# First block's inner pairs of fields 0 to 3 moved from the Vector engine to GpSimd, between that block's embedding gathers

A Trainium2 kernel in raw Bass, reviewed for correctness before it was run.

## The reference

~~~python
import numpy as np
import jax
import jax.numpy as jnp
def _softmax(x, axis=-1):
    return jax.nn.softmax(x, axis=axis)
def _gelu(x):
    return jax.nn.gelu(x, approximate=True)
def _silu(x):
    return jax.nn.silu(x)
def _sigmoid(x):
    return jax.nn.sigmoid(x)
def _layernorm(x, axis=-1, eps=1e-05):
    m = jnp.mean(x, axis=axis, keepdims=True)
    v = jnp.var(x, axis=axis, keepdims=True)
    return (x - m) / jnp.sqrt(v + eps)
def _scatter_add(tgt, idx, src, axis=0):
    return tgt.at[idx].add(src)
def _segment_sum(src, seg, n):
    return jax.ops.segment_sum(src, seg, n)
kernel_name = 'mk_dlrm_tower_d1_rec_r8_be876a'
def setup_inputs(seed: int=0):
    np.random.seed(seed)
    _w = jnp.asarray
    def _rec_inputs():
        import jax
        import jax.numpy as jnp
        _tk = jax.random.key(seed)
        dense_ctx = jax.random.normal(jax.random.fold_in(_tk, 190), (2048, 16), jnp.float32)
        ids = jnp.stack([jax.random.randint(jax.random.fold_in(_tk, 200 + f), (2048,), 0, v, jnp.int32) for f, v in enumerate([1000, 1250, 1000, 12500, 1000, 1250, 1250, 12500, 1000, 12500, 12500, 12500, 1250, 1250, 12500, 1250])], axis=1)
        tbl_0 = 0.05 * jax.random.normal(jax.random.fold_in(_tk, 500 + 0), (1000, 256), jnp.float32)
        tbl_1 = 0.05 * jax.random.normal(jax.random.fold_in(_tk, 500 + 1), (1250, 256), jnp.float32)
        tbl_2 = 0.05 * jax.random.normal(jax.random.fold_in(_tk, 500 + 2), (1000, 256), jnp.float32)
        tbl_3 = 0.05 * jax.random.normal(jax.random.fold_in(_tk, 500 + 3), (12500, 256), jnp.float32)
        tbl_4 = 0.05 * jax.random.normal(jax.random.fold_in(_tk, 500 + 4), (1000, 256), jnp.float32)
        tbl_5 = 0.05 * jax.random.normal(jax.random.fold_in(_tk, 500 + 5), (1250, 256), jnp.float32)
        tbl_6 = 0.05 * jax.random.normal(jax.random.fold_in(_tk, 500 + 6), (1250, 256), jnp.float32)
        tbl_7 = 0.05 * jax.random.normal(jax.random.fold_in(_tk, 500 + 7), (12500, 256), jnp.float32)
        tbl_8 = 0.05 * jax.random.normal(jax.random.fold_in(_tk, 500 + 8), (1000, 256), jnp.float32)
        tbl_9 = 0.05 * jax.random.normal(jax.random.fold_in(_tk, 500 + 9), (12500, 256), jnp.float32)
        tbl_10 = 0.05 * jax.random.normal(jax.random.fold_in(_tk, 500 + 10), (12500, 256), jnp.float32)
        tbl_11 = 0.05 * jax.random.normal(jax.random.fold_in(_tk, 500 + 11), (12500, 256), jnp.float32)
        tbl_12 = 0.05 * jax.random.normal(jax.random.fold_in(_tk, 500 + 12), (1250, 256), jnp.float32)
        tbl_13 = 0.05 * jax.random.normal(jax.random.fold_in(_tk, 500 + 13), (1250, 256), jnp.float32)
        tbl_14 = 0.05 * jax.random.normal(jax.random.fold_in(_tk, 500 + 14), (12500, 256), jnp.float32)
        tbl_15 = 0.05 * jax.random.normal(jax.random.fold_in(_tk, 500 + 15), (1250, 256), jnp.float32)
        _rk = jax.random.fold_in(_tk, 7)
        W_top1 = 0.125 * jax.random.normal(jax.random.fold_in(_tk, 801), (64, 512), jnp.float32)
        W_top2 = 0.0441942 * jax.random.normal(jax.random.fold_in(_tk, 802), (512, 256), jnp.float32)
        W_top3 = 0.0625 * jax.random.normal(jax.random.fold_in(_tk, 803), (256, 1), jnp.float32)
        b_top1 = jnp.zeros((512,), jnp.float32)
        b_top2 = jnp.zeros((256,), jnp.float32)
        return (dense_ctx, ids, tbl_0, tbl_1, tbl_2, tbl_3, tbl_4, tbl_5, tbl_6, tbl_7, tbl_8, tbl_9, tbl_10, tbl_11, tbl_12, tbl_13, tbl_14, tbl_15, W_top1, b_top1, W_top2, b_top2, W_top3)
    dense_ctx, ids, tbl_0, tbl_1, tbl_2, tbl_3, tbl_4, tbl_5, tbl_6, tbl_7, tbl_8, tbl_9, tbl_10, tbl_11, tbl_12, tbl_13, tbl_14, tbl_15, W_top1, b_top1, W_top2, b_top2, W_top3 = _rec_inputs()
    def _L0_rec_setup():
        import jax, jax.numpy as jnp
        import numpy as np
        B, F, E = (512, 16, 256)
        N_LAYERS = 3
        key = jax.random.key(seed)
        k1, k2, k3 = jax.random.split(key, 3)
        x = jax.random.normal(k1, (B, F, E), dtype=jnp.float32)
        Ws = jax.random.normal(k2, (N_LAYERS, F, F * F), dtype=jnp.float32) * 0.05
        bs = jax.random.normal(k3, (N_LAYERS, F), dtype=jnp.float32) * 0.05
        return {'x': x, 'Ws': Ws, 'bs': bs}
    _L0_rec_all = _L0_rec_setup()
    _L0_rec_in = {k: v for k, v in _L0_rec_all.items() if k in ('Ws', 'bs')}
    del _L0_rec_all
    return {'dense_ctx': dense_ctx, 'ids': ids, 'tbl_0': tbl_0, 'tbl_1': tbl_1, 'tbl_2': tbl_2, 'tbl_3': tbl_3, 'tbl_4': tbl_4, 'tbl_5': tbl_5, 'tbl_6': tbl_6, 'tbl_7': tbl_7, 'tbl_8': tbl_8, 'tbl_9': tbl_9, 'tbl_10': tbl_10, 'tbl_11': tbl_11, 'tbl_12': tbl_12, 'tbl_13': tbl_13, 'tbl_14': tbl_14, 'tbl_15': tbl_15, 'W_top1': W_top1, 'b_top1': b_top1, 'W_top2': W_top2, 'b_top2': b_top2, 'W_top3': W_top3, 'L0_rec_Ws': _L0_rec_in['Ws'], 'L0_rec_bs': _L0_rec_in['bs']}
def reference(dense_ctx, ids, tbl_0, tbl_1, tbl_2, tbl_3, tbl_4, tbl_5, tbl_6, tbl_7, tbl_8, tbl_9, tbl_10, tbl_11, tbl_12, tbl_13, tbl_14, tbl_15, W_top1, b_top1, W_top2, b_top2, W_top3, L0_rec_Ws, L0_rec_bs):
    import jax
    import jax.numpy as jnp
    def _L0_rec_ref(x, Ws, bs):
        import jax, jax.numpy as jnp
        import numpy as np
        B, F, E = (512, 16, 256)
        N_LAYERS = 3
        B_, F_, E_ = x.shape
        n_layers = Ws.shape[0]
        xk = x
        outs = []
        for i in range(n_layers):
            z = jnp.einsum('bfe,bge->bfge', x, xk).reshape(B_, F_ * F_, E_)
            z = jnp.swapaxes(z, 1, 2)
            z = jnp.einsum('bcl,oc->bol', z, Ws[i]) + bs[i][None, :, None]
            z = jax.nn.relu(z)
            z = jnp.sum(z, axis=-1)
            outs.append(z)
            xk = jnp.broadcast_to(z[:, :, None], (B_, F_, E_))
        return jnp.concatenate(outs, axis=1)
    e = jnp.stack([tbl_0[ids[:, 0]], tbl_1[ids[:, 1]], tbl_2[ids[:, 2]], tbl_3[ids[:, 3]], tbl_4[ids[:, 4]], tbl_5[ids[:, 5]], tbl_6[ids[:, 6]], tbl_7[ids[:, 7]], tbl_8[ids[:, 8]], tbl_9[ids[:, 9]], tbl_10[ids[:, 10]], tbl_11[ids[:, 11]], tbl_12[ids[:, 12]], tbl_13[ids[:, 13]], tbl_14[ids[:, 14]], tbl_15[ids[:, 15]]], axis=1)
    z = _L0_rec_ref(e, L0_rec_Ws, L0_rec_bs)
    z = z.reshape(z.shape[0], -1)
    h = jnp.concatenate([z, dense_ctx], axis=1)
    h = jnp.maximum(h @ W_top1 + b_top1, 0.0)
    h = jnp.maximum(h @ W_top2 + b_top2, 0.0)
    y = h @ W_top3
    return y
_drawn_inputs = setup_inputs
def setup_inputs(seed=0):
    import zlib
    import numpy as np
    out = dict(_drawn_inputs(seed))
    spreads = {'b_top1': (0.0, 2.0), 'b_top2': (0.0, 2.0)}
    factors = {'dense_ctx': 8.0}
    for name, (base, spread) in spreads.items():
        noise = np.random.default_rng([zlib.crc32(name.encode()), seed]).standard_normal(out[name].shape)
        drawn = base * np.exp(spread * noise) if base else spread * noise
        out[name] = jnp.asarray(drawn.astype(out[name].dtype))
    for name, factor in factors.items():
        out[name] = (out[name] * factor).astype(out[name].dtype)
    return out
~~~

## The kernel before

This version passed the check below.

Parts that the change does not touch are left out, as marked.

~~~python
from contextlib import ExitStack
import numpy as np
import concourse.bass as bass
from concourse import mybir
F32 = mybir.dt.float32
I32 = mybir.dt.int32
U32 = mybir.dt.uint32
ALU = mybir.AluOpType
ACT = mybir.ActivationFunctionType
P = 128
NF = 16
E = 256
HALVES = 2
NL = 3
NQ = 4
QF = NF // NQ
GROUPS = 4
GR = P // GROUPS
BANK = 512
BLOCK = QF * QF * P
UNITS = ((1, 0), (2, 0), (2, 1), (3, 0), (3, 1), (3, 2))
NU = len(UNITS)
PARTS = ("u0", "u1", "u2", "sq", "u3", "u4", "u5", "i0", "i1")
PAIRS = (("u0", "u1"), ("u2", "sq"), ("u3", "u4"), ("u5",), ("i0", "i1"))
LAST_PARTS = ("u0", "u1", "u2", "sq", "u3", "i0", "u4", "i1", "u5")
LAST_PAIRS = (("u0", "u1"), ("u2", "sq"), ("u3", "u4"), ("i0", "i1"), ("u5",))
NPARTS, NPAIRS = len(PARTS), len(PAIRS)
TILES = NQ * HALVES
TBANK = {(0, 0): 2, (0, 1): 2, (1, 0): 2, (1, 1): 0, (2, 0): 1, (2, 1): 2, (3, 0): 0, (3, 1): 1}
TFORMER = {(0, 0): (2, 1), (0, 1): (0, 0), (1, 0): (0, 1), (1, 1): (3, 0),
           (2, 0): (3, 1), (2, 1): (1, 0), (3, 0): (1, 1), (3, 1): (2, 0)}
FIRST_TBANK = TBANK | {(0, 0): 0, (0, 1): 1}
FIRST_TFORMER = {(1, 1): (0, 0), (2, 0): (0, 1), (2, 1): (1, 0), (3, 0): (1, 1), (3, 1): (2, 0)}
FIRST_READ = (1, 0)
WARM = {"first": 28, "second": 22, "last": 14, "tail": 10, "end": 8}
PROD_RING = 3
INTRA = 6
VECTOR_INNER = (1,)
PIECES = 2
OP = NF // PIECES
SLICES = 4
TURN = ("feat", "mlp_a", "mlp_b", "yt", "mlp_c")
MLP_SLOTS = ("mlp_a", "mlp_b", "mlp_c")
MLP_GROUP = 4
MLP_STEPS = 7
TAIL_GROUPS = (3, 1)
LAST_OP = 4
TAIL_MOVERS = (("scalar",) * 6 + ("vector",),
               ("scalar", "vector", "scalar", "vector", "scalar", "vector", "scalar"))
VECTOR_SUMS = {(2, 1): 4, (2, 2): 8, (1, 1): 7, (1, 2): 6}
def build(nc, tables, ids, w0t, w12t, bias0, bias12, dense, w1, b1, w2, b2, w3,
          identity, sel0, fold, y_out):
    NB = ids.shape[1] // NF
    H1, H2 = w1.shape[1], w2.shape[2]
    M1, M2 = H1 // P, H2 // P
    KH = w1.shape[0]
    ND = dense.shape[0]
    NT = NB // MLP_GROUP - 1
    LAST = NB - 1
    MC = MLP_GROUP * P
    with ExitStack() as ctx:
        def sb(name, shape, dt=F32):
            return ctx.enter_context(nc.sbuf_tensor(name, shape, dt))
        def ps(name, shape):
            return ctx.enter_context(nc.psum_tensor(name, shape, F32))
        def sem(name):
            return ctx.enter_context(nc.semaphore(name))
        x_rows = sb("x_rows", [P, 2, NF, E])
        xt = sb("xt", [P, 2, HALVES, NF, P])
        sq = sb("sq", [P, HALVES, NF * P])
        prod = sb("prod", [P, PROD_RING, HALVES, BLOCK])
        intra = sb("intra", [P, 2, HALVES, 2, INTRA * P])
        relu0 = sb("relu0", [P, 2, BANK])
        zs_sb = sb("zs_sb", [P, P])
        yt_sb = sb("yt_sb", [P, QF, P])
        z_all = sb("z_all", [P, 2, NL, NF])
        y_last = sb("y_last", [P, QF, GROUPS, 2, LAST_OP])
        outer = sb("outer", [P, PIECES, OP, NF * NF])
        feat = sb("feat", [KH, NB * P])
        h1 = sb("h1", [P, M1, MC])
        h2 = sb("h2", [P, M2, MC])
        y_row = sb("y_row", [1, MC])
        zeros = sb("zeros", [P, NF * NF])
        ids_sb = sb("ids_sb", [P, NB * NF], I32)
        w0_sb = sb("w0_sb", [P, HALVES, 2, GR])
        w12_sb = sb("w12_sb", [P, HALVES, GR])
        bias0_sb = sb("bias0_sb", [P, 1])
        bias12_sb = sb("bias12_sb", [P, 2, NF])
        ident = sb("ident", [P, P])
        sel0_sb = sb("sel0_sb", [P, 3, GR])
        fold_sb = sb("fold_sb", [P, NF])
        w1_sb = sb("w1_sb", [KH, H1])
        b1_sb = sb("b1_sb", [P, M1])
        w2_sb = sb("w2_sb", [P, M1, H2])
        b2_sb = sb("b2_sb", [P, M2])
        w3_sb = sb("w3_sb", [P, M2])
        t_ps = ps("t_ps", [P, 3, QF, P])
        z_ps = ps("z_ps", [P, 2, BANK])
        y_ps = ps("y_ps", [P, QF, GROUPS, 2, NF])
        turn_ps = ps("turn_ps", [P, BANK])
        zs_ps = ps("zs_ps", [P, BANK])
        ident_loaded = sem("ident_loaded")
        setup_loaded = sem("setup_loaded")
        ids_first = sem("ids_first")
        ids_loaded = sem("ids_loaded")
        mlp_loaded = sem("mlp_loaded")
        gathered = [[sem(f"gathered{par}{q}") for q in range(NQ)] for par in range(2)]
        transposed = sem("transposed")
        copied = sem("copied")
        squared = sem("squared")
        multiplied = sem("multiplied")
        pool_multiplied = sem("pool_multiplied")
        intra_first = sem("intra_first")
        intra_done = sem("intra_done")
        intra_shared = sem("intra_shared")
        contracted = sem("contracted")
        rectified = sem("rectified")
        summed = sem("summed")
        zs_moved = sem("zs_moved")
        folded = sem("folded")
        z0_moved = sem("z0_moved")
        z_ready = sem("z_ready")
        y_turned = sem("y_turned")
        outer_done = sem("outer_done")
        y_copied = sem("y_copied")
        pool_outer = sem("pool_outer")
        sliced = sem("sliced")
        zeroed = sem("zeroed")
        vector_summed = sem("vector_summed")
        vector_moved = sem("vector_moved")
        turn_ready = sem("turn_ready")
        turn_moved = sem("turn_moved")
        tail_ready = sem("tail_ready")
        tail_moved = sem("tail_moved")
        stored = sem("stored")
        SETUP_LOADS = 6
        MLP_LOADS = 6
        GATHER = 16 * QF
        block = ctx.enter_context(nc.Block())
        def tile(b, q, half):
            return TILES * b + HALVES * q + half
        def pairs_of(b):
            return LAST_PAIRS if b == LAST else PAIRS
        def part(b, name):
            return NPARTS * b + (LAST_PARTS if b == LAST else PARTS).index(name)
        def tbank(b, q, half):
            return (FIRST_TBANK if b == 0 else TBANK)[q, half]
        def copies(b, q, half):
            return tile(b, q, 1 - half if (b, q) == (0, FIRST_READ[0]) else half) + 1
        def weights_of(names):
            return 1 if "sq" in names else 3 - len(names) if len(names) == 1 else 0
        def pair_no(b, k):
            return NPAIRS * b + k
        def product(b, u, half):
            return HALVES * (NU * b + u) + half
        def last_unit():
            return x_rows[:, (LAST - 1) % 2, :, :].rearrange("p (h f) e -> p h (f e)", h=HALVES)
        def unit_part(m):
            return part(m // NU, f"u{m % NU}")
        def vector_sums(b, layer):
            return VECTOR_SUMS.get((NB - b, layer), 0)
        def z_count(b, layer):
            n = 2 * NF * b + NF * layer
            return n - vector_count(b, layer)
        def vector_count(b, layer):
            return sum(n for (back, at), n in VECTOR_SUMS.items() if (NB - back, at) <= (b, layer))
        def slices(b, layer):
            return SLICES if (b, layer) < (LAST - 1, 2) else 0
        def op(b):
            return LAST_OP if b == LAST else OP
        def vector_channels(b):
            return NF - LAST_OP if b == LAST else NF
        def piece(b, layer, o):
            return 2 * PIECES * b + vector_channels(b) // op(b) * (layer - 1) + o // op(b)
        def mlp_slot(frame, kind):
            t, at = divmod(frame - MLP_GROUP - 1, MLP_GROUP)
            s = MLP_SLOTS.index(kind)
            if t < 0 or frame > LAST:
                return None
            if kind == "mlp_c":
                done = t if frame == LAST else t - 1
                return (done, M1 + M2, range(M2)) if done >= 0 and (at == 0 or frame == LAST) else None
            if at < 2:
                return t, 2 * at + s, range(1)
            if frame == LAST:
                return t, M1 + s, range(M1)
            return t, M1 + at - 2, range(M1 // 2 * s, M1 // 2 * (s + 1))
        def ends_step(frame, kind):
            at = mlp_slot(frame, kind)
            return at is not None and at[2].stop in (1, M2 if at[1] == M1 + M2 else M1)
        def has_turn(frame, kind):
            if kind == "feat":
# ... lines 193 to 196 left out
        def turn(frame, kind):
            before = sum(has_turn(f, k) for f in range(frame) for k in TURN)
            return before + sum(has_turn(frame, k) for k in TURN[:TURN.index(kind)])
        def mlp_turn(t, i):
            for frame in range(NB):
# ... lines 202 to 204 left out
        def tail_moves(g, i, engine):
            return sum(TAIL_MOVERS[at // MLP_STEPS][at % MLP_STEPS] == engine for at in range(MLP_STEPS * g + i))
        def wait_tail_moved(waiter, g, i):
            engine = TAIL_MOVERS[g][i]
            moved = {"scalar": tail_moved, "vector": vector_moved}[engine]
            waiter.wait_ge(moved, tail_moves(g, i + 1, engine))
        def tail_bank(g, i):
            lo, hi = tail_columns(g)
            n = hi - lo
            if i == M1 + M2:
                at = 0 if g == 0 else MC - n
                return t_ps[0:1, 2, :, :].rearrange("p f s -> p (f s)")[:, at:at + n]
            if g == 0 and i < 3:
                return t_ps[:, i, :, :].rearrange("p f s -> p (f s)")[:, 0:n]
# ... lines 219 to 223 left out
        def tail_columns(g):
            first = sum(TAIL_GROUPS[:g]) * P
            return first, first + TAIL_GROUPS[g] * P
        @block.sync
        def _(sp):
# ... lines 229 to 237 left out
            sp.dma_start(fold_sb[:, :], fold).then_inc(setup_loaded, 16)
            sp.wait_ge(gathered[0][NQ - 1], GATHER)
            sp.dma_start(feat[KH - ND:KH, :], dense).then_inc(mlp_loaded, 16)
            sp.dma_start(w1_sb[:, :], w1).then_inc(mlp_loaded, 16)
            sp.dma_start(b1_sb[:, :], b1).then_inc(mlp_loaded, 16)
            sp.dma_start(w2_sb[:, :, :], w2).then_inc(mlp_loaded, 16)
            sp.dma_start(b2_sb[:, :], b2).then_inc(mlp_loaded, 16)
            sp.dma_start(w3_sb[:, :], w3).then_inc(mlp_loaded, 16)
            for t in range(NT):
                sp.wait_ge(turn_moved, mlp_turn(t, MLP_STEPS - 1) + 1)
                sp.dma_start(y_out[:, t * MC:(t + 1) * MC], y_row[:, :]).then_inc(stored, 16)
            for g in range(len(TAIL_GROUPS)):
                lo, hi = tail_columns(g)
                wait_tail_moved(sp, g, MLP_STEPS - 1)
                sp.dma_start(y_out[:, NT * MC + lo:NT * MC + hi], y_row[:, lo:hi]).then_inc(stored, 16)
            sp.wait_ge(stored, 16 * (NT + len(TAIL_GROUPS)))
        @block.gpsimd
        def _(pool):
            def gather(b, first, last):
                if not b < NB:
                    return
                par = b % 2
                for f in range(first, last):
                    if b >= 2 and (f == first or f % QF == 0):
                        pool.wait_ge(transposed, tile(b - 2, f // QF, 1) + 1)
                    pool.indirect_dma_start(
                        out=x_rows[:, par, f, :], out_offset=None, in_=tables[f],
                        in_offset=bass.IndirectOffsetOnAxis(ap=ids_sb[:, NF * b + f:NF * b + f + 1].bitcast(U32), axis=0),
                    ).then_inc(gathered[par][f // QF], 16)
            def inner_pairs(b, pair, apart):
                pool.wait_ge(copied, tile(b, 2 * pair + 1, 1) + 1)
                pool.wait_ge(contracted, part(b - 1, f"i{pair}") + 1)
                x = xt[:, b % 2, :, 2 * pair * QF:(2 * pair + 2) * QF, :].rearrange("p h (q i) s -> p h q (i s)", i=QF)
                q = 1 if pair == 0 and b in VECTOR_INNER else 0
                for d in apart:
                    at = sum(QF - nearer for nearer in range(1, d)) * P
                    n = (QF - d) * P
                    pool.tensor_tensor(intra[:, pair, :, q:, at:at + n], x[:, :, q:, 0:n],
                                       x[:, :, q:, d * P:d * P + n], ALU.mult).then_inc(intra_done, 1)
            def multiply_last_unit(half):
                q, r = UNITS[NU - 1]
                pool.wait_ge(copied, tile(LAST, q, half) + 1)
                pool.wait_ge(transposed, tile(LAST - 1, NQ - 1, 1) + 1)
                pool.tensor_tensor(
                    last_unit()[:, half, :].rearrange("p (f g s) -> p f g s", f=QF, g=QF),
                    xt[:, LAST % 2, half, q * QF:(q + 1) * QF, :].unsqueeze(2).to_broadcast([P, QF, QF, P]),
                    xt[:, LAST % 2, half, r * QF:(r + 1) * QF, :].unsqueeze(1).to_broadcast([P, QF, QF, P]),
                    ALU.mult).then_inc(pool_multiplied, 1)
            def outer_last(layer):
                if layer == 1:
                    pool.wait_ge(y_copied, 1)
                    pool.wait_ge(z0_moved, NB)
                pool.wait_ge(z_ready, z_count(LAST, layer - 1))
                pool.wait_ge(vector_summed, vector_count(LAST, layer - 1))
                o = NF - LAST_OP
                y = y_last[:, :, :, layer - 1, :].rearrange("p f c o -> p o (f c)")
                pool.tensor_tensor(
                    outer[:, o // OP, o % OP:o % OP + LAST_OP, :].rearrange("p o (f g) -> p o f g", f=NF),
                    y.unsqueeze(3).to_broadcast([P, LAST_OP, NF, NF]),
                    z_all[:, LAST % 2, layer - 1, :].unsqueeze(1).unsqueeze(1).to_broadcast([P, LAST_OP, NF, NF]),
                    ALU.mult).then_inc(pool_outer, 1)
            pool.wait_ge(ids_first, 16)
            gather(0, 0, 2 * QF)
            gather(0, 2 * QF, 3 * QF)
            pool.wait_ge(transposed, tile(0, 1, 1) + 1)
            gather(0, 3 * QF, NF)
            pool.wait_ge(transposed, tile(0, 2, 1) + 1)
            pool.wait_ge(ids_loaded, 16)
            gather(1, 0, QF)
            pool.wait_ge(transposed, tile(0, 3, 0) + 1)
            gather(1, QF, 2 * QF)
            pool.wait_ge(transposed, tile(0, 3, 1) + 1)
            gather(1, 2 * QF, 3 * QF)
            pool.wait_ge(contracted, part(0, "u2") + 1)
            gather(1, 3 * QF, NF)
            pool.wait_ge(transposed, tile(1, 0, 1) + 1)
            gather(2, 0, QF)
            for b in range(1, NB):
                inner_pairs(b, 0, (1,))
                gather(b + 1, QF, 2 * QF)
                inner_pairs(b, 0, (2, 3))
                gather(b + 1, 2 * QF, 3 * QF)
                inner_pairs(b, 1, (1,))
                gather(b + 1, 3 * QF, NF)
                inner_pairs(b, 1, (2, 3))
                gather(b + 2, 0, QF)
            multiply_last_unit(0)
            multiply_last_unit(1)
            outer_last(1)
            outer_last(2)
        @block.vector
        def _(dve):
            def multiply(b, u):
                q, r = UNITS[u]
                par = b % 2
                m = NU * b + u
                for half in range(HALVES):
                    if (b, q, half) == (0, *FIRST_READ):
                        dve.wait_ge(transposed, tile(b, q, half) + 1)
                    else:
                        dve.wait_ge(copied, copies(b, q, half))
                    if half == 0 and m >= PROD_RING:
                        dve.wait_ge(contracted, unit_part(m - PROD_RING) + 1)
                    dve.tensor_tensor(
                        prod[:, m % PROD_RING, half, :].rearrange("p (f g s) -> p f g s", f=QF, g=QF),
                        t_ps[:, tbank(b, q, half), :, :].unsqueeze(2).to_broadcast([P, QF, QF, P]),
                        xt[:, par, half, r * QF:(r + 1) * QF, :].unsqueeze(1).to_broadcast([P, QF, QF, P]),
                        ALU.mult).then_inc(multiplied, 1)
            def inner_pairs_first(q):
                dve.wait_ge(copied, tile(0, q, 1) + 1)
                x = xt[:, 0, :, q * QF:(q + 1) * QF, :].rearrange("p h i s -> p h (i s)")
                at = 0
                for d in (1, 2, 3):
                    n = (QF - d) * P
                    dve.tensor_tensor(intra[:, q // 2, :, q % 2, at:at + n], x[:, :, 0:n], x[:, :, d * P:d * P + n],
                                      ALU.mult).then_inc(intra_first, 1)
                    at += n
            def inner_pairs_shared(b):
                if b not in VECTOR_INNER:
                    return
                dve.wait_ge(copied, tile(b, 0, 1) + 1)
                dve.wait_ge(contracted, part(b - 1, "i0") + 1)
                x = xt[:, b % 2, :, 0:QF, :].rearrange("p h i s -> p h (i s)")
                at = 0
                for d in (1, 2, 3):
                    n = (QF - d) * P
                    dve.tensor_tensor(intra[:, 0, :, 0, at:at + n], x[:, :, 0:n], x[:, :, d * P:d * P + n],
                                      ALU.mult).then_inc(intra_shared, 1)
                    at += n
            def outer_piece(b, layer, o):
                if not 0 <= b < NB:
                    return
                n = op(b)
                m = NF - slices(b, layer)
                if m < NF:
                    dve.wait_ge(sliced, SLICES * (2 * b + layer))
                else:
                    if layer == 1:
                        dve.wait_ge(z0_moved, b + 1)
                        dve.wait_ge(y_turned, b + 1)
                        if b == LAST:
                            dve.wait_ge(y_copied, 1)
                    dve.wait_ge(z_ready, z_count(b, layer - 1))
                    dve.wait_ge(vector_summed, vector_count(b, layer - 1))
                y = y_ps[:, :, :, layer - 1, o:o + n].rearrange("p f c o -> p o (f c)")
                dve.tensor_tensor(
                    outer[:, o // OP, o % OP:o % OP + n, :].rearrange("p o (f g) -> p o f g", f=NF)[:, :, :, 0:m],
                    y.unsqueeze(3).to_broadcast([P, n, NF, m]),
                    z_all[:, b % 2, layer - 1, 0:m].unsqueeze(1).unsqueeze(1).to_broadcast([P, n, NF, m]),
                    ALU.mult).then_inc(outer_done, 1)
            def outer_pieces(b, layer):
                for o in range(0, vector_channels(b), op(b)):
                    outer_piece(b, layer, o)
            def vector_sum(b, layer, first, last):
                dve.wait_ge(zeroed, 1)
                for o in range(first, last):
                    if o < vector_channels(b):
                        dve.wait_ge(outer_done, piece(b, layer, o) + 1)
                    else:
                        dve.wait_ge(pool_outer, layer)
                    dve.scalar_tensor_tensor(
                        outer[:, o // OP, o % OP, :], outer[:, o // OP, o % OP, :],
                        bias12_sb[:, layer - 1, o:o + 1], zeros[:, :], ALU.add, ALU.max,
                        accum_out=z_all[:, b % 2, layer, o:o + 1]).then_inc(vector_summed, 1)
            def tail_vector_move(g, i):
                lo, hi = tail_columns(g)
                src = tail_bank(g, i)
                dve.wait_ge(tail_ready, MLP_STEPS * g + i + 1)
                if i == M1 + M2:
                    dve.wait_ge(stored, 16 * NT)
                    dve.tensor_copy(y_row[:, lo:hi], src).then_inc(vector_moved, 1)
                    return
                out, bias = (h1[:, i, lo:hi], b1_sb[:, i:i + 1]) if i < M1 else (h2[:, i - M1, lo:hi], b2_sb[:, i - M1:i - M1 + 1])
                dve.tensor_scalar(out, src, bias, 0.0, ALU.add, ALU.max).then_inc(vector_moved, 1)
            dve.memset(zeros[:, :], 0.0).then_inc(zeroed, 1)
            for frame in range(LAST):
                b = frame
                if b == 0:
                    inner_pairs_first(0)
                multiply(b, 0)
                if b == 0:
                    inner_pairs_first(1)
                multiply(b, 1)
                multiply(b, 2)
                if b == 0:
                    inner_pairs_first(2)
                outer_pieces(b - 1, 1)
                multiply(b, 3)
                multiply(b, 4)
                multiply(b, 5)
                if b == 0:
                    inner_pairs_first(3)
                inner_pairs_shared(b)
                outer_pieces(b - 1, 2)
            multiply(LAST, 0)
            multiply(LAST, 1)
            multiply(LAST, 2)
            multiply(LAST, 3)
            outer_pieces(LAST - 1, 1)
            multiply(LAST, 4)
            vector_sum(LAST - 1, 1, 12, 16)
            outer_pieces(LAST - 1, 2)
            vector_sum(LAST - 1, 2, 8, 16)
            outer_pieces(LAST, 1)
            vector_sum(LAST, 1, 9, 16)
            outer_pieces(LAST, 2)
            vector_sum(LAST, 2, 10, 16)
            tail_vector_move(0, 6)
            tail_vector_move(1, 1)
            tail_vector_move(1, 3)
            tail_vector_move(1, 5)
        @block.scalar
        def _(act):
            def copy_tile(b, q, half):
                if not b < NB:
                    return
                act.wait_ge(transposed, tile(b, q, half) + 1)
                if (b, q, half) == (0, *FIRST_READ):
                    act.wait_ge(multiplied, product(b, 0, half) + 1)
                if (q, half) == (0, 0) and b >= 2:
                    act.wait_ge(multiplied, product(b - 1, 0, 0))
                    act.wait_ge(turn_ready, turn(b - 2, "yt") + 1)
                    if b == 2:
                        act.wait_ge(intra_first, 3 * NQ)
                    else:
                        act.wait_ge(intra_done, INTRA * (b - 2))
                    if b - 2 in VECTOR_INNER:
                        act.wait_ge(intra_shared, 3 * (VECTOR_INNER.index(b - 2) + 1))
                act.activation(xt[:, b % 2, half, q * QF:(q + 1) * QF, :], t_ps[:, tbank(b, q, half), :, :],
                               ACT.Copy).then_inc(copied, 1)
            def square(b, half):
                if half == 0:
                    act.wait_ge(copied, tile(b, 3, 1) + 1)
                    if b > 0:
                        act.wait_ge(contracted, part(b - 1, "sq") + 1)
                act.activation(sq[:, half, :], xt[:, b % 2, half, :, :].rearrange("p f s -> p (f s)"),
                               ACT.Square).then_inc(squared, 1)
            def rectify(b, k):
                if not 0 <= b < NB:
                    return
                m = pair_no(b, k)
                act.wait_ge(contracted, part(b, pairs_of(b)[k][-1]) + 1)
                if m >= 2:
                    act.wait_ge(summed, m - 1)
                n = INTRA * 2 // GROUPS * P if pairs_of(b)[k][0] == "i0" else BANK
                act.activation(relu0[:, m % 2, 0:n], z_ps[:, m % 2, 0:n], ACT.Relu,
                               bias=bias0_sb[:, :]).then_inc(rectified, 1)
            def move_zs(b):
                if not 0 <= b < NB:
                    return
                act.wait_ge(summed, pair_no(b, NPAIRS - 1) + 1)
                act.activation(zs_sb[:, :], zs_ps[:, 0:P], ACT.Copy).then_inc(zs_moved, 1)
            def move_z0(b):
                if not 0 <= b < NB:
                    return
                act.wait_ge(folded, b + 1)
                act.activation(z_all[:, b % 2, 0, :], zs_ps[:, P:P + NF], ACT.Copy).then_inc(z0_moved, 1)
            def move_yt(b):
                if not b < NB:
                    return
                act.wait_ge(turn_ready, turn(b, "yt") + 1)
                act.activation(yt_sb[:, :, :].rearrange("p f s -> p (f s)"), turn_ps[:, :],
                               ACT.Copy).then_inc(turn_moved, 1)
            def slice_outer(b, layer):
                if b < 0 or slices(b, layer) == 0:
                    return
                if layer == 1:
                    act.wait_ge(z0_moved, b + 1)
                    act.wait_ge(y_turned, b + 1)
                if layer == 2 or b > 0:
                    act.wait_ge(z_ready, z_count(b, layer - 1))
                y = y_ps[:, :, :, layer - 1, :].rearrange("p f c o -> p o (f c)")
                out = outer[:, :, :, :].rearrange("p k i (f g) -> p (k i) f g", f=NF)
                for g in range(NF - SLICES, NF):
                    act.activation(out[:, :, :, g], y, ACT.Copy,
                                   scale=z_all[:, b % 2, layer - 1, g:g + 1]).then_inc(sliced, 1)
            def sum_outer(b, layer, first, last):
                if not 0 <= b < NB:
                    return
                for o in range(first, min(last, NF - vector_sums(b, layer))):
                    if o == first or o % op(b) == 0:
                        act.wait_ge(outer_done, piece(b, layer, o) + 1)
                    act.activation(outer[:, o // OP, o % OP, :], outer[:, o // OP, o % OP, :], ACT.Relu,
                                   bias=bias12_sb[:, layer - 1, o:o + 1],
# ... lines 522 to 620 left out
            sum_outer(LAST - 1, 2, 0, 4)
            rectify(LAST, 4)
            move_yt(LAST)
            move_zs(LAST)
            sum_outer(LAST - 1, 2, 4, 8)
            copy_y_last()
            move_z0(LAST)
            mlp_in(LAST, "mlp_c")
            move_feat(LAST - 1)
            sum_outer(LAST, 1, 0, 2)
            sum_outer(LAST, 1, 2, 4)
            sum_outer(LAST, 1, 4, 6)
            sum_outer(LAST, 1, 6, 8)
            tail_move(0, 0)
            sum_outer(LAST, 1, 8, 10)
            tail_move(0, 1)
            tail_move(0, 2)
            tail_move(0, 3)
            sum_outer(LAST, 2, 0, 2)
            sum_outer(LAST, 2, 2, 4)
            sum_outer(LAST, 2, 4, 6)
            sum_outer(LAST, 2, 6, 8)
            sum_outer(LAST, 2, 8, 10)
            tail_move(0, 4)
            tail_move(0, 5)
            move_feat(LAST)
            tail_move(1, 0)
            tail_move(1, 2)
            tail_move(1, 4)
            tail_move(1, 6)
        @block.tensor
        def _(pe):
            def transpose_tile(b, q, half):
                if not b < NB:
                    return
                par = b % 2
                if half == 0:
                    pe.wait_ge(gathered[par][q], GATHER * (b // 2 + 1))
                fq, fhalf = FIRST_TFORMER.get((q, half), (NQ, 0)) if b == 0 else TFORMER[q, half]
                fb = b if (fq, fhalf) < (q, half) else b - 1
                if fb >= 0:
                    pe.wait_ge(copied, copies(fb, fq, fhalf))
                    if fq > 0:
                        pe.wait_ge(multiplied, product(fb, UNITS.index((fq, fq - 1)), fhalf) + 1)
                for i in range(QF):
                    mm = pe.transpose(t_ps[:, tbank(b, q, half), i, :],
                                      x_rows[:, par, q * QF + i, half * P:(half + 1) * P], ident[:, :])
                mm.then_inc(transposed, 1)
            def contract(b, name):
                if not 0 <= b < NB:
                    return
                pairs = pairs_of(b)
                k = next(i for i, names in enumerate(pairs) if name in names)
                slot = pairs[k].index(name)
                m = pair_no(b, k)
                if slot == 0 and m >= 2:
                    pe.wait_ge(rectified, m - 1)
                if name[0] == "i":
                    pair = int(name[1])
                    if b == 0:
                        pe.wait_ge(intra_first, 3 * 2 * (pair + 1))
                    else:
                        pe.wait_ge(intra_done, INTRA * (b - 1) + 3 * (pair + 1))
                    if pair == 0 and b in VECTOR_INNER:
                        pe.wait_ge(intra_shared, 3 * (VECTOR_INNER.index(b) + 1))
                    src = intra[:, pair, :, :, :].rearrange("p h q n -> p h (q n)")
                elif name == "sq":
                    pe.wait_ge(squared, HALVES * (b + 1))
                    src = sq
                elif (b, name) == (LAST, f"u{NU - 1}"):
                    pe.wait_ge(pool_multiplied, 1)
                    src = last_unit()
                else:
                    u = int(name[1])
                    pe.wait_ge(multiplied, product(b, u, 1) + 1)
                    src = prod[:, (NU * b + u) % PROD_RING, :, :]
                n = src.shape[2] // GROUPS
                for half in range(HALVES):
                    if half == 1 and (b, name) == (LAST, f"u{NU - 1}"):
                        pe.wait_ge(pool_multiplied, HALVES)
                    for j in range(GROUPS):
                        mm = pe.matmul(z_ps[j * GR:(j + 1) * GR, m % 2, 0:n], w0_sb[:, half, slot, :],
                                       src[:, half, j * n:(j + 1) * n],
                                       start=(slot == 0 and half == 0),
                                       stop=(slot == len(pairs[k]) - 1 and half == HALVES - 1))
                mm.then_inc(contracted, 1)
            def sum_pairs(b, k):
                if not 0 <= b < NB:
                    return
                m = pair_no(b, k)
                pe.wait_ge(rectified, m + 1)
                if k == 0 and b > 0:
                    pe.wait_ge(z0_moved, b)
                n = INTRA * 2 // GROUPS if pairs_of(b)[k][0] == "i0" else GROUPS
                for c in range(n):
                    mm = pe.matmul(zs_ps[c * GR:(c + 1) * GR, 0:P], sel0_sb[:, weights_of(pairs_of(b)[k]), :],
                                   relu0[:, m % 2, c * P:(c + 1) * P],
                                   start=(k == 0), stop=(k == NPAIRS - 1), skip_group_check=True)
                mm.then_inc(summed, 1)
            def fold_z0(b):
                if not 0 <= b < NB:
                    return
                pe.wait_ge(zs_moved, b + 1)
                pe.matmul(zs_ps[:, P:P + NF], zs_sb[:, :], fold_sb[:, :], start=True, stop=True).then_inc(folded, 1)
            def form_yt(b):
                if not b < NB:
                    return
                pe.wait_ge(turn_moved, turn(b, "yt"))
                pe.wait_ge(copied, tile(b, 3, 1) + 1)
                for half in range(HALVES):
                    for c in range(GROUPS):
                        mm = pe.matmul(turn_ps[c * GR:(c + 1) * GR, :], w12_sb[:, half, :],
                                       xt[:, b % 2, half, c * QF:(c + 1) * QF, :],
                                       start=(half == 0), stop=(half == HALVES - 1))
                mm.then_inc(turn_ready, 1)
            def turn_y(b):
                if not 0 <= b < NB:
                    return
                pe.wait_ge(turn_moved, turn(b, "yt") + 1)
                if b > 0:
                    pe.wait_ge(outer_done, piece(b - 1, 2, NF - 1) + 1)
# ... lines 742 to 803 left out
            def mlp_in(frame, kind):
                at = mlp_slot(frame, kind)
                if at is not None:
                    mlp(*at)
            def keep_warm(when):
                out = t_ps[:, 0, 0, :] if when == "last" else turn_ps[:, 0:P] if when == "end" else zs_ps[:, 0:P]
# ... lines 810 to 902 left out
def kernel(**inputs):
# ... lines 904 to 944 left out
    args = [nc.dram_tensor(f"in_{k}", v.shape, mybir.dt.from_np(v.dtype), kind="ExternalInput").ap()
            for k, v in arrays.items()]
    out = nc.dram_tensor("out_y", (1, n), F32, kind="ExternalOutput").ap()
# ... lines 948 to 951 left out
~~~

## The change

At the start of the kernel the Vector engine is on the critical path, while GpSimd waits between gathers. The change takes the six inner products of the first four fields of block 0 off the Vector engine and issues them on GpSimd as single products, each after one more gather of that block. A new semaphore, `intra_early`, counts these products. The `intra_first` counts drop accordingly, so the TensorE contraction and the later reuse of `xt` still wait for all inner products.

~~~diff
--- before.py
+++ after.py
@@ -35,8 +35,9 @@
 WARM = {"first": 28, "second": 22, "last": 14, "tail": 10, "end": 8}
 PROD_RING = 3
 INTRA = 6
 VECTOR_INNER = (1,)
+EARLY_PAIRS = tuple((i, j) for i in range(QF) for j in range(i + 1, QF))
 PIECES = 2
 OP = NF // PIECES
 SLICES = 4
 TURN = ("feat", "mlp_a", "mlp_b", "yt", "mlp_c")
@@ -110,8 +111,9 @@
         squared = sem("squared")
         multiplied = sem("multiplied")
         pool_multiplied = sem("pool_multiplied")
         intra_first = sem("intra_first")
+        intra_early = sem("intra_early")
         intra_done = sem("intra_done")
         intra_shared = sem("intra_shared")
         contracted = sem("contracted")
         rectified = sem("rectified")
@@ -295,13 +297,20 @@
                     outer[:, o // OP, o % OP:o % OP + LAST_OP, :].rearrange("p o (f g) -> p o f g", f=NF),
                     y.unsqueeze(3).to_broadcast([P, LAST_OP, NF, NF]),
                     z_all[:, LAST % 2, layer - 1, :].unsqueeze(1).unsqueeze(1).to_broadcast([P, LAST_OP, NF, NF]),
                     ALU.mult).then_inc(pool_outer, 1)
+            def inner_pair_early(i, j):
+                x = xt[:, 0, :, 0:QF, :].rearrange("p h i s -> p h (i s)")
+                at = (sum(QF - nearer for nearer in range(1, j - i)) + i) * P
+                pool.tensor_tensor(intra[:, 0, :, 0, at:at + P], x[:, :, i * P:(i + 1) * P],
+                                   x[:, :, j * P:(j + 1) * P], ALU.mult).then_inc(intra_early, 1)
             pool.wait_ge(ids_first, 16)
             gather(0, 0, 2 * QF)
-            gather(0, 2 * QF, 3 * QF)
-            pool.wait_ge(transposed, tile(0, 1, 1) + 1)
-            gather(0, 3 * QF, NF)
+            pool.wait_ge(copied, tile(0, 0, 1) + 1)
+            for n, (i, j) in enumerate(EARLY_PAIRS):
+                gather(0, 2 * QF + n, 2 * QF + n + 1)
+                inner_pair_early(i, j)
+            gather(0, 2 * QF + len(EARLY_PAIRS), NF)
             pool.wait_ge(transposed, tile(0, 2, 1) + 1)
             pool.wait_ge(ids_loaded, 16)
             gather(1, 0, QF)
             pool.wait_ge(transposed, tile(0, 3, 0) + 1)
@@ -411,10 +420,8 @@
                 dve.tensor_scalar(out, src, bias, 0.0, ALU.add, ALU.max).then_inc(vector_moved, 1)
             dve.memset(zeros[:, :], 0.0).then_inc(zeroed, 1)
             for frame in range(LAST):
                 b = frame
-                if b == 0:
-                    inner_pairs_first(0)
                 multiply(b, 0)
                 if b == 0:
                     inner_pairs_first(1)
                 multiply(b, 1)
@@ -457,9 +464,10 @@
                 if (q, half) == (0, 0) and b >= 2:
                     act.wait_ge(multiplied, product(b - 1, 0, 0))
                     act.wait_ge(turn_ready, turn(b - 2, "yt") + 1)
                     if b == 2:
-                        act.wait_ge(intra_first, 3 * NQ)
+                        act.wait_ge(intra_early, len(EARLY_PAIRS))
+                        act.wait_ge(intra_first, 3 * (NQ - 1))
                     else:
                         act.wait_ge(intra_done, INTRA * (b - 2))
                     if b - 2 in VECTOR_INNER:
                         act.wait_ge(intra_shared, 3 * (VECTOR_INNER.index(b - 2) + 1))
@@ -677,9 +685,10 @@
                     pe.wait_ge(rectified, m - 1)
                 if name[0] == "i":
                     pair = int(name[1])
                     if b == 0:
-                        pe.wait_ge(intra_first, 3 * 2 * (pair + 1))
+                        pe.wait_ge(intra_early, len(EARLY_PAIRS))
+                        pe.wait_ge(intra_first, 3 * (2 * pair + 1))
                     else:
                         pe.wait_ge(intra_done, INTRA * (b - 1) + 3 * (pair + 1))
                     if pair == 0 and b in VECTOR_INNER:
                         pe.wait_ge(intra_shared, 3 * (VECTOR_INNER.index(b) + 1))
~~~

## The check

The check is the build for the chip, then a run in the instruction-level simulator with its race detector on. The run must end, and the outputs must be finite and agree with the reference within bounds. The ways it can end:

A. it passes
B. a data race: two accesses to the same memory (SBUF, PSUM or DRAM) that nothing orders, a PSUM bank conflict among them
C. a semaphore race: a wait that different increments can meet, or an increment or clear that is not ordered with a wait and can change what the wait sees
D. deadlock or hang: instructions wait on each other for ever, whether the build finds the cycle, the simulator stops, or the run times out
E. NaN or inf turns up in an output or on the way
F. wrong values: finite, but they differ from the reference by more than the check allows
G. a read of memory that was never written or still holds another tile's data, or an access out of bounds
H. the build refuses the kernel: no space, an operand or instruction that the hardware rules do not allow, or a check of the builder such as low-precision accumulation
I. the chip stops the program with an error

## The review, before the run

**Layout of the moved products.** For pair (i, j) with d = j − i, `at = (sum(QF - nearer ...) + i) * P`. This gives d=1 blocks 0, 1, 2, d=2 blocks 3, 4 and d=3 block 5. These are the columns `inner_pairs_first(0)` filled, and all six are written. Each operand is [128, 2, 128]. Safe.

**GpSimd reads of `xt`.** `pool.wait_ge(copied, tile(0, 0, 1) + 1)` is copied ≥ 2. ScalarE copies (0,0) and (0,1) first, so both halves of fields 0 to 3 are present. Safe.

**Counts.** `intra_early` gets 6 increments, and both waits ask for 6. `intra_first` now gets 9, from q = 1, 2, 3. TensorE asks for 3·(2·0+1) = 3 for i0 and 3·3 = 9 for i1, and `copy_tile(2, 0, 0)` asks for 3·(NQ−1) = 9. All are reachable, and each covers the right writers.

**Reuse of `intra` and `xt`.** Block 1 overwrites `intra[:, 0]` only after `contracted` for block 0's i0, which itself waits for `intra_early`. ScalarE overwrites `xt` parity 0 for block 2 only after both semaphores. Safe.

**Gathers.** Fields 8 to 13 are issued in the loop and 14 to 15 after it, so each `gathered[0][q]` still receives 64. `x_rows` parity 0 has no earlier user. The dropped wait on `transposed` protected no buffer.

**Deadlock.** GpSimd waits for copied ≥ 2, which needs only fields 0 to 3, and those gathers are already issued. No cycle.

**What the removed Vector call also provided.** `inner_pairs_first(0)` began with `dve.wait_ge(copied, tile(0, q, 1) + 1)`, that is copied ≥ 2. It was the Vector engine's first wait, and it covered the following `multiply(0, 0)`. That cover is now gone.

In `multiply(0, 0)`, unit 0 is (q, r) = (1, 0). For half 0, (0, 1, 0) equals `(0, *FIRST_READ)`, so the only wait is `dve.wait_ge(transposed, tile(b, q, half) + 1)`, that is transposed ≥ 3. With m = 0 there is no `contracted` wait.

The instruction reads two things. `t_ps` bank 2 is covered by `transposed`. The other operand, `xt[:, par, half, r * QF:(r + 1) * QF, :]`, is `xt[:, 0, 0, 0:4, :]`, which ScalarE writes in `copy_tile(0, 0, 0)`. It needs copied ≥ 1.

Does transposed ≥ 3 imply copied ≥ 1? Tile (0,1,0) goes to bank 2. `FIRST_TFORMER` has no entry for (1, 0), so the former defaults to `(NQ, 0)`, `fb` becomes −1 and no `copied` wait is issued. Banks 0 and 1 take (0,0) and (0,1), also without a former. The first transpose that waits on `copied` is (0,1,1), one tile later in TensorE order.

The GpSimd wait on `copied` cannot help either, because fields 4 to 7 are gathered before it. The only earlier Vector instruction is the `zeros` memset. No happens-before path leads from the ScalarE write to this Vector read.

Half 1 is safe: `copies(0, 1, 1)` = 3 implies tiles (0,0) and (0,1) are copied.

In time the copy probably finishes first, since two more tiles are transposed and four more gathers must land. The values would then be right, but a detector that follows semaphores has no edge to accept. If the copy were late, the read would meet unwritten bytes.

**Least trusted place:** half 0 of `multiply(0, 0)`, now the Vector engine's first real work. A `dve.wait_ge(copied, 1)` there would restore the order. The remaining doubt is the TensorE main sequence left out of the listing, which might hold a wait on `copied` before tile (0,1,0), though nothing shown suggests it.

A 8%, B 84%, C 1%, D 2%, E 1%, F 1%, G 2%, H 1%, I 0%.

Forecast: B

## The result

The version failed with a data race.

~~~text
RaceCondition: Single-core race (core 0)
READ(xt) without proper synchronization with prior op WRITE(xt) which is Activation instruction #1, but this READ is only synchronized with Activation instructions through #0.
Prior Instruction I-1851 : ACT Activation wait:S[transposed]>=1 out=[dt.float32@xt_set:[[8192, 128], [1, 512]]] in=[dt.float32@t_ps_set:[[1536, 128], [1, 512]], 0, 1, 0] func=ActivationFunctionType.Copy  update:S[copied]++1
Current Instruction I-1148 : DVE TensorTensor wait:S[transposed]>=3 out=[dt.float32@prod_set:[[12288, 128], [1, 2048]]] in=[dt.float32@t_ps_set+1024:[[1536, 128], [128, 4], [0, 4], [1, 128]], dt.float32@xt_set:[[8192, 128], [0, 4], [1, 512]]] op=AluOpType.mult  update:S[multiplied]++1
~~~

## The repair

A later version passed the same check. Against the failing version:

~~~diff
--- before.py
+++ after.py
@@ -336,18 +336,19 @@
             outer_last(2)
         @block.vector
         def _(dve):
             def multiply(b, u):
                 q, r = UNITS[u]
                 par = b % 2
                 m = NU * b + u
                 for half in range(HALVES):
                     if (b, q, half) == (0, *FIRST_READ):
+                        dve.wait_ge(copied, tile(b, 0, half) + 1)
                         dve.wait_ge(transposed, tile(b, q, half) + 1)
                     else:
                         dve.wait_ge(copied, copies(b, q, half))
                     if half == 0 and m >= PROD_RING:
                         dve.wait_ge(contracted, unit_part(m - PROD_RING) + 1)
                     dve.tensor_tensor(
                         prod[:, m % PROD_RING, half, :].rearrange("p (f g s) -> p f g s", f=QF, g=QF),
                         t_ps[:, tbank(b, q, half), :, :].unsqueeze(2).to_broadcast([P, QF, QF, P]),
                         xt[:, par, half, r * QF:(r + 1) * QF, :].unsqueeze(1).to_broadcast([P, QF, QF, P]),
~~~

## Why

**The fault.** The change removes `inner_pairs_first(0)` from the head of the Vector engine's stream. That call began with `dve.wait_ge(copied, tile(0, q, 1) + 1)`, which for q = 0 is copied ≥ 2. After it, every later Vector instruction was ordered behind ScalarE's copies of tiles (0,0,0) and (0,0,1). The next call, `multiply(b, 0)`, relied on that wait without stating it.

In the failing version the Vector engine runs the memset of `zeros` and then `multiply(0, 0)`. Unit 0 is (q, r) = (1, 0). For half 0 the test `(b, q, half) == (0, *FIRST_READ)` is true, so the only wait is `dve.wait_ge(transposed, tile(b, q, half) + 1)`, which is transposed ≥ 3. The `contracted` wait does not apply, because m = 0 is below `PROD_RING`.

That special branch protects the PSUM operand, tile (0,1,0), which the Vector engine reads straight from `t_ps`. The second operand is `xt[:, par, half, r * QF:(r + 1) * QF, :]`, with par = 0, half = 0 and r = 0. It is the first 512 elements of each `xt` row, and ScalarE writes it from tile (0,0,0).

**How the message arises.** The prior instruction is the Activation with `wait:S[transposed]>=1`, writing `xt_set` at offset 0 for 512 elements and raising `copied`. The current one is the TensorTensor with `wait:S[transposed]>=3`. It reads `t_ps_set+1024`, which is bank 2, the bank of tile (0,1,0), and it reads `xt_set` at offset 0 over the same 512 elements.

Transposed ≥ 3 orders the Vector engine behind three TensorE tiles. None of those three waits for `copied`: (0,0), (0,1) and (1,0) have no entry in `FIRST_TFORMER`, so `fb` is −1. The first transposed tile that does wait is (0,1,1), the fourth. The copy is a side branch from the first tile, and nothing joins it back before the read. That is why the read is synchronized only through Activation #0 while the write is #1.

**The repair.** The one added line is `dve.wait_ge(copied, tile(b, 0, half) + 1)` in the `FIRST_READ` branch. With b = 0 and half = 0 it asks for copied ≥ 1. The prior instruction in the message is the one that copies tile (0,0,0) and raises that semaphore.

One is enough, because from `xt` half 0 reads only half 0 of fields 0 to 3. Half 1 takes the other branch and waits for `copies(0, 1, 1)`, which is 3.

The wait adds no cycle: the copy waits only for transposed ≥ 1, which does not depend on the Vector engine. This is a cure and not a silencing of the checker, because it supplies the missing producer-to-consumer edge. The version with this line passed the same check. The diff contains no other change, and the new `intra_early` semaphore and its counts stayed as they were.

**What is not settled.** The message calls the write prior but gives no simulated times, and it does not say what Activation #0 denotes. Nothing shown tells whether the values would have been wrong in that run.

## On a chip

The ordering is missing on a chip too: the architecture page of the Trainium skill says the engines run in parallel and synchronize only through semaphores, so a late ScalarE copy would let the Vector engine multiply by whatever `xt` held before. Whether it happens depends on the slack between the first tile's copy and the third tile's transpose. No hardware run is shown.

## The review in hindsight

The forecast was right, and so was the place. What decided it was asking what the removed call had provided besides its products: "It was the Vector engine's first wait, and it covered the following `multiply(0, 0)`." The review then checked whether transposed ≥ 3 could imply copied ≥ 1 by way of `FIRST_TFORMER`, and closed that path. The tool's two instructions are the pair it named. The `dve.wait_ge(copied, 1)` it proposed has the same value as the wait in the repair.

One remark was not tested. The review says the copy probably finishes first, partly since "four more gathers must land". `gather(0, 0, 2 * QF)` issues those gathers right after the first four with no wait between, so the code does not fix how much slack they give. The forecast did not depend on it.

## What to carry to other kernels

When work moves from one engine to another, list the waits that leave the old engine's stream along with it, and find which later instructions there depended on them. For the first instruction left behind, check every operand against its own wait. A semaphore that proves one operand ready says nothing of another operand written by a third engine, unless the signalling engine, before that signal, waited for that write, directly or through a chain of other waits.
